# A change to a kernel

A Trainium2 kernel in raw Bass. Each change is traced through the code before it is run; then its result is given, and at the end why.

## The inputs

From the reference program:

~~~python
kernel_name = 'mk_flamingo_gated_d1_seqx_r8_08fc00'
~~~

The reference program's inputs, by name, type and shape:

~~~text
x: float32 [64, 128, 128]
ctx_768: float32 [64, 77, 96]
g_xattn: float32 [1]
g_ffn: float32 [1]
L0_xattn_Wq: float32 [128, 128]
L0_xattn_bq: float32 [128]
L0_xattn_Wk: float32 [96, 128]
L0_xattn_bk: float32 [128]
L0_xattn_Wv: float32 [96, 128]
L0_xattn_bv: float32 [128]
L0_xattn_Wo: float32 [128, 128]
L0_xattn_bo: float32 [128]
L0_ffn_router_w: float32 [32, 128]
L0_ffn_router_bias: float32 [32]
L0_ffn_gate_w: float32 [32, 128, 128]
L0_ffn_up_w: float32 [32, 128, 128]
L0_ffn_down_w: float32 [32, 128, 128]
L0_ffn_sgate_w: float32 [512, 128]
L0_ffn_sup_w: float32 [512, 128]
L0_ffn_sdown_w: float32 [128, 512]
~~~

## The kernel

This version passes the check below. Parts that the changes do not touch are left out, as marked.

~~~python
from contextlib import ExitStack
import concourse.bass as bass
from concourse import mybir
F32 = mybir.dt.float32
BF16 = mybir.dt.bfloat16
U32 = mybir.dt.uint32
I32 = mybir.dt.int32
ALU = mybir.AluOpType
ACT = mybir.ActivationFunctionType
AX_X = mybir.AxisListType.X
B, T, D = 64, 128, 128
NKV, CKV = 77, 96
NH = 16
HD = D // NH
CLAMP = 10000.0
EPS = 1e-5
E, H = 32, 128
TOPK = 4
HS = 512
NS = HS // 128
TOKENS = B * T
CHUNKS = B // 4
EARLY = 2
MID = 8
ROW = D + 2
STRIDE = TOKENS + 128
DUMMY = E * STRIDE
XROWS = DUMMY + 128
TILES = 288
U3 = 18
X_PARTS = (2, 14, 16, 32)
TG = TILES // U3
EAT = 20
TW = EAT + U3 + 2
EHALF = 12
PER = 2
UNIT_AT = (6, 14)
PADS_SP = 16
NOWHERE = 1 << 20
C_ID, C_TRI, C_ONE, C_IOTA, C_EOFF, C_T, C_DEST, C_STEP, C_PADD, C_P, C_MASK, C_IND, C_TIND, C_END = (
    0, 128, 256, 384, 416, 448, 468, 472, 476, 477, 478, 482, 490, 498)
W_Q, W_O, W_R, W_SG, W_SU, W_SD, W_END = 0, 128, 256, 288, 800, 1312, 1824
V_RB, V_BO, V_BQ, V_GX, V_GF, V_END = 0, 32, 160, 161, 162, 163
GH = 4
NG = NH // GH
GK = GH * NKV
CH = GK // 128
TAIL = GK - 128 * CH
FILLS = NG * CH // 4 + 1
GC = GH * HD + GH
GS = 4 * GC
def build(nc, x, ctxT, wkv, wts, vecs, consts, gu, dn, out):
    x_rows = nc.dram_tensor("x_rows", (XROWS, ROW), F32).ap()
    y_rows = nc.dram_tensor("y_rows", (TOKENS * TOPK, D), F32).ap()
    tab_dram = nc.dram_tensor("tab_dram", (TG, TW), I32).ap()
    with ExitStack() as stack:
        def sb(name, shape, dt=F32):
            return stack.enter_context(nc.sbuf_tensor(name, shape, dt))
        def sem(name):
            return stack.enter_context(nc.semaphore(name))
        def sems(name, n=2):
            return [sem(f"{name}{i}") for i in range(n)]
        cst = sb("cst", [128, C_END])
        w = sb("w", [128, W_END])
        vec = sb("vec", [128, V_END])
        wkv_sb = sb("wkv_sb", [CKV + 1, 2 * D])
        w_gu = sb("w_gu", [128, E * 2 * H])
        w_dn = sb("w_dn", [128, E * D])
        x_all = sb("x_all", [128, B * D])
        x2T_all = sb("x2T_all", [128, TOKENS])
        x2T = sb("x2T", [128, T])
        tg = sb("tg", [128, 2])
        eps = sb("eps", [128, 1])
# ... lines 74 to 78 left out
        ident = cst[:, C_ID:C_ID + 128]
# ... lines 80 to 132 left out
        row2 = sb("row2", [128, U3])
        tab = sb("tab", [128, TW], I32)
        basei = sb("basei", [1, E], I32)
        tab_sb = sb("tab_sb", [1, TG * TW], I32)
        pad = sb("pad", [128, ROW])
        xin = sb("xin", [128, U3, ROW])
        xT = sb("xT", [128, 2, 128])
        sg = sb("sg", [128, 2, H])
        h = sb("h", [128, 2, H])
        hT = sb("hT", [128, 2, 128])
        y_sb = sb("y_sb", [128, U3, D])
        ssg = sb("ssg", [128, 2, 512])
        hs = sb("hs", [128, 2, 512])
        yld = w_gu[:, 0:16 * TOPK * D].rearrange("p (s q k d) -> p s q k d", s=4, q=4, k=TOPK)
        ps = stack.enter_context(nc.psum_tensor("ps", [128, 8, 512], F32))
        bank = [ps[:, i, :] for i in range(8)]
        ps_p, ps_o, ps_f, ps_b = bank[4:8]
        ps_xT, ps_gu, ps_hT, ps_dn, ps_g, ps_u, ps_y = bank[0], bank[1:3], bank[3], bank[4], bank[5], bank[6], bank[7]
        ov = ps[:, 5:7, :].rearrange("p b n -> p (b n)")[:, 0:NG * GS].rearrange("p (g c) -> p g c", c=GS)
        s_cst, s_w, s_vec, s_wkv, s_moe = sem("s_cst"), sem("s_w"), sem("s_vec"), sem("s_wkv"), sem("s_moe")
        s_x = sems("s_x", 4)
        s_zero, s_tg, s_eps, s_bq, s_b2g = (sem(n) for n in ("s_zero", "s_tg", "s_eps", "s_bq", "s_b2g"))
        s_tri, s_base0, s_dest0, s_pad = sem("s_tri"), sem("s_base0"), sem("s_dest0"), sem("s_pad")
        ctx_in, sent = sems("ctx_in"), sems("sent")
        names = ("st1_d mv1_d lv1_d rs1_d xc_d xn_d xnT_p xnT_d kv_p kv_d q_p q_d vt_p vt_d s_p mx_d mxc_d diff_d relu_d "
                 "pt_p pt_d pv_p rden_d on_d oT_p oT_d y_p xb_d x1_d st2_d mv2_d lv2_d rs2_d x2_d x2T_p x2T_d x2Ta_d "
                 "lg_p lg_d top_d ntop_d idx_d idxf_d oh_d pre_p pos_d base_d prod_d slotf_d slot_d e4_d "
                 "rse_d gate_d pidx_d dest_d")
        S = {n: sem(n) for n in names.split()}
        (st1_d, mv1_d, lv1_d, rs1_d, xc_d, xn_d, xnT_p, xnT_d, kv_p, kv_d, q_p, q_d, vt_p, vt_d, s_p, mx_d, mxc_d, diff_d,
         relu_d, pt_p, pt_d, pv_p, rden_d, on_d, oT_p, oT_d, y_p, xb_d, x1_d, st2_d, mv2_d, lv2_d, rs2_d,
         x2_d, x2T_p, x2T_d, x2Ta_d, lg_p, lg_d, top_d, ntop_d, idx_d, idxf_d, oh_d, pre_p, pos_d, base_d, prod_d,
         slotf_d, slot_d, e4_d, rse_d, gate_d, pidx_d, dest_d) = S.values()
        t_step, t_tab, t_store, t_load, t_padded, t_padded2, t_basei = (sem(n) for n in (
            "t_step", "t_tab", "t_store", "t_load", "t_padded", "t_padded2", "t_basei"))
        xin_in, y_sent = sems("xin_in", U3), sems("y_sent", U3)
        xT_p, xT_d, gu_p, sg_d, h_d, hT_p, hT_d, dn_p, y_d = (sems(n, PER) for n in (
            "xT_p", "xT_d", "gu_p", "sg_d", "h_d", "hT_p", "hT_d", "dn_p", "y_d"))
        yld_in, out_sent = sems("yld_in", 4), sems("out_sent")
        sg_p, ssg_d, hs_d, sy_p, take_d, acc_d = (sem(n) for n in ("sg_p", "ssg_d", "hs_d", "sy_p", "take_d", "acc_d"))
        def need(eng, s, count):
            if not isinstance(count, int) or count > 0:
                eng.wait_ge(s, count)
        passed = sem("passed")
        half_d = sem("half_d")
        def need_first(eng, s, count):
            need(eng, s, count)
            if not isinstance(count, int):
                eng.sem_inc(passed, 1)
        def pipeline(eng, step):
            for i in range(-2, 4):
                step(i, i % 2, lambda k, i=i: 0 <= i + k < B)
            with eng.Fori(1, B // 4 - 1) as j:
                for u in range(4):
                    step(4 * j + u, u % 2, lambda k: True)
            for i in range(B - 4, B + 3):
                step(i, i % 2, lambda k, i=i: 0 <= i + k < B)
        def upto(m, u, each, slots=2):
            return each * ((m - u) // slots) if isinstance(m, int) else each // slots * (m - u)
        def counts(eng, j, last=0, dma=False):
            per_body, each = (1, 16) if dma else (U3 // PER, 1)
            return [None] * dma + [each * (per_body * j + k) if isinstance(j, int) else eng.to_reg(each * (per_body * j + k))
                    for k in range(0 if dma else -1, last + 1)]
        def tile_done(eng, places, n, u):
            need(eng, places[u % len(places)], n[u // len(places) + 2])
        def after(ins, places, n, u):
            count = n[u // len(places) + 2]
            return ins._wait_ge(places[u % len(places)], count)
        def bodies(body, fori):
            body(0, 0, 0, first=True)
            body(1, 0, 1)
            with fori(1, MID - 1) as c:
                body(2 * c, c, 0)
                body(2 * c + 1, c, 1)
            body(TG - 2, MID - 1, 0)
            body(TG - 1, MID - 1, 1, last=True)
        def numbers(eng, numbers_sb, at, n, top):
            return nc.values_load_multi_w_load_instructions(
                numbers_sb[0:1, bass.ds(at, n)], engines=[eng.engine], min_val=0, max_val=top,
                skip_runtime_bounds_check_because="the table is computed within its bounds")[1]
        block = stack.enter_context(nc.Block())
        @block.sync
        def _(sp):
            xv = x.rearrange("b t d -> t b d")
            def load_x(q):
                first, n = sum(X_PARTS[:q]), X_PARTS[q]
                sp.dma_start(x_all[:, first * D:(first + n) * D].rearrange("p (b d) -> p b d", d=D),
                             xv[:, first:first + n, :]).then_inc(s_x[q], 16)
            def load_ctx(m, u):
                sp.dma_start(ctx_sb[:, u, :], ctxT[:, bass.ds(m * NKV, NKV)]).then_inc(ctx_in[u], 16)
            load_x(0)
            sp.dma_start(vec[:, :], vecs).then_inc(s_vec, 16)
# ... lines 225 to 229 left out
            load_x(1)
            sp.wait_ge(s_pad, 3)
            sp.dma_start(x_rows[DUMMY:DUMMY + 128, :], pad[:, :]).then_inc(t_padded, 16)
            half = E * H
            later = {0: lambda: load_x(2),
                     1: lambda: load_x(3),
                     2: lambda: sp.dma_start(w_gu[:, 0:half], gu[:, 0:half]).then_inc(s_moe, 16),
                     3: lambda: sp.dma_start(w_gu[:, half:], gu[:, half:]).then_inc(s_moe, 16),
                     B - 4: lambda: sp.dma_start(w[:, W_SG:], wts[:, W_SG:]).then_inc(s_moe, 16),
                     B - 3: lambda: sp.dma_start(w_dn[:, :], dn).then_inc(s_moe, 16)}
            def step(i, u, has):
                if has(2) and not (isinstance(i, int) and i < 0):
                    need(sp, kv_p, i + 1)
                    load_ctx(i + 2, u)
                if isinstance(i, int) and i in later:
                    later[i]()
            pipeline(sp, step)
            sp.wait_ge(t_basei, 1)
            def paddings(e):
                for first in numbers(sp, basei, 4 * e, 4, XROWS - 128):
                    sp.dma_start(x_rows[bass.ds(first, 128), :], pad[:, :]).then_inc(t_padded, 16)
            with sp.Fori(0, 2) as e:
                paddings(e)
            sp.wait_ge(t_tab, 2)
            sp.dma_start(tab_dram, tab[0:TG, :]).then_inc(t_store, 16)
            with sp.Fori(2, PADS_SP // 4) as e:
                paddings(e)
            sp.wait_ge(t_store, 16)
            sp.dma_start(tab_sb[:, :], tab_dram.rearrange("(o n) k -> o (n k)", o=1)).then_inc(t_load, 16)
            sp.wait_ge(t_load, 16)
            sp.wait_ge(t_padded, 16 * (PADS_SP + 1))
            sp.wait_ge(t_padded2, 16 * (E - PADS_SP))
            for u in range(2):
                sp.wait_ge(sent[u], 64 * (B // 2))
            def load_tiles(j):
                firsts = numbers(sp, tab_sb, j * TW, U3, XROWS - 128)
                for u in range(U3):
                    need(sp, y_sent[u], 16 * j)
                    sp.dma_start(xin[:, u, :], x_rows[bass.ds(firsts[u], 128), :]).then_inc(xin_in[u], 16)
            load_tiles(0)
            with sp.Fori(1, TG) as j:
                load_tiles(j)
            for u in range(U3):
                sp.wait_ge(y_sent[u], 16 * TG)
            yv = y_rows.rearrange("(t p k) d -> p t (k d)", p=T, k=TOPK)
            outv = out.rearrange("b t d -> t b d")
            def load_y(c, v):
                if c >= 4:
                    sp.wait_ge(acc_d, c - 3)
                sp.dma_start(yld[:, v, :, :, :].rearrange("p q k d -> p q (k d)"),
                             yv[:, 4 * c:4 * c + 4, :]).then_inc(yld_in[v], 16)
            def store(c, v):
                sp.wait_ge(acc_d, c + 1)
                sp.dma_start(outv[:, 4 * c:4 * c + 4, :],
                             x_all[:, 4 * c * D:4 * (c + 1) * D].rearrange("p (q d) -> p q d", d=D)).then_inc(
                                 out_sent[v], 16)
# ... lines 286 to 294 left out
        def _(pool):
            pool.wait_ge(s_cst, 16)
            nc.gpsimd.tensor_copy(dest[:, 1, :], cst[:, C_DEST:C_DEST + TOPK]).then_inc(s_dest0, 1)
            nc.gpsimd.memset(pad[:, :], 0.0).then_inc(s_pad, 1)
            pool.wait_ge(s_pad, 1)
# ... lines 300 to 302 left out
            def step(i, u, has):
                o = 1 - u
                if isinstance(i, int) and i in (-2, 0, 3):
                    for q in {-2: (0,), 0: (1,), 3: (2, 3)}[i]:
                        pool.wait_ge(s_x[q], 16)
                if has(0):
                    need_first(pool, xn_d, i + 1)
                    xi = x_all[:, bass.ds(i * D, D)]
                    nc.gpsimd.tensor_tensor(xi, xi, bias2[:, :], ALU.add).then_inc(xb_d, 1)
                if has(2):
                    m = i + 2
                    need(pool, rs1_d, m + 1)
                    need(pool, xnT_p, m - 1)
                    need_first(pool, xn_d, m)
                    nc.gpsimd.tensor_tensor(xc[:, :], x_all[:, bass.ds(m * D, D)],
                                            mv1[:, u, 0:1].broadcast_to([128, D]), ALU.subtract).then_inc(xc_d, 1)
                    need(pool, xc_d, m + 1)
                    nc.gpsimd.tensor_tensor(xn[:, u, :], xc[:, :], rs1[:, u:u + 1].broadcast_to([128, D]),
                                            ALU.mult).then_inc(xn_d, 1)
                if has(-3):
                    m, v = i - 3, o
                    need(pool, pos_d, m + 1)
                    nc.gpsimd.tensor_tensor(prod[:, :, :], onehot[:, :, :],
                                            pos[:, :].unsqueeze(1).broadcast_to([128, TOPK, E]),
                                            ALU.mult).then_inc(prod_d, 1)
                    need(pool, sent[v], upto(m, v, 64))
                    need_first(pool, dest_d, m)
                    nc.gpsimd.tensor_copy(payload[:, v, :, D:D + 1].rearrange("p k o -> p (k o)").bitcast(U32),
                                          dest[:, 1 - v, :]).then_inc(pidx_d, 1)
                    need(pool, pidx_d, m + 1)
                    nc.gpsimd.tensor_tensor(dest[:, v, :], dest[:, 1 - v, :], cst[:, C_STEP:C_STEP + TOPK],
                                            ALU.add).then_inc(dest_d, 1)
                    need_first(pool, slot_d, m + 1)
                    for k in range(TOPK):
                        nc.gpsimd.indirect_dma_start(
                            x_rows, bass.IndirectOffsetOnAxis(ap=slot[:, v, k:k + 1], axis=0),
                            payload[:, v, k, :], None).then_inc(sent[v], 16)
            pipeline(pool, step)
            def scatter(n, u):
                if u % 2 == 0:
                    need_first(pool, y_d[(u + 1) % PER], n[(u + 1) // PER + 2])
                nc.gpsimd.indirect_dma_start(
                    y_rows, bass.IndirectOffsetOnAxis(ap=xin[:, u, D:D + 1].bitcast(U32), axis=0), y_sb[:, u, :], None,
                    bounds_check=TOKENS * TOPK - 1, oob_is_err=False).then_inc(y_sent[u], 16)
            with pool.Fori(0, TG) as j:
                n = counts(pool, j, U3 // PER)
# ... lines 349 to 351 left out
        def _(act):
# ... lines 353 to 359 left out
            def step(i, u, has):
                o = 1 - u
                def relu(n):
                    p = prob[:, u, 2 * n:2 * n + 2, 0:128 * CH]
                    need(act, diff_d, 2 * i + n + 1)
                    nc.scalar.activation(p, p, ACT.Relu, scale=-1.0).then_inc(relu_d, 1)
                def relu_tails():
                    need(act, diff_d, 2 * i)
                    need(act, pt_p, FILLS * (i - 1))
                    nc.scalar.activation(ptail[:, o, :, 0:TAIL], prob[:, o, :, 128 * CH:GK], ACT.Relu,
                                         scale=-1.0).then_inc(relu_d, 1)
                def fill(f):
                    n = 4 if f < FILLS - 1 else NG // 2
                    need(act, pt_p, FILLS * (i - 1) + f + 1)
                    need(act, pv_p, FILLS * (i - 2) + f + 1)
                    nc.scalar.activation(pT[:, f, 0:n, :].rearrange("p a b -> p (a b)"), ps_p[:, 0:n * T], ACT.Exp,
                                         scale=-1.0).then_inc(pt_d, 1)
# ... lines 377 to 387 left out
                if has(1):
                    need(act, xnT_p, i + 2)
                    need(act, q_p, i)
                    nc.scalar.copy(xnT[:, o, :], ps_f[:, 0:T]).then_inc(xnT_d, 1)
                if has(-2):
                    need(act, oT_p, i - 1)
                    need(act, y_p, i - 2)
                    nc.scalar.copy(oT[:, :], ps_b[:, 0:T]).then_inc(oT_d, 1)
                if has(-3):
                    need(act, ntop_d, i - 2)
# ... lines 398 to 431 left out
                if has(-2):
                    need(act, x2T_p, i - 1)
                    need(act, lg_p, i - 2)
                    nc.scalar.copy(x2T[:, :], ps_b[:, 0:T]).then_inc(x2T_d, 1)
                    nc.scalar.copy(x2T_all[:, bass.ds((i - 2) * T, T)], ps_b[:, 0:T]).then_inc(x2Ta_d, 1)
            pipeline(act, step)
            nc.scalar.preload_act_table(ACT.Silu)
            def ssilu(n, u):
                need(act, sg_p, 2 * n + 1)
                need(act, hs_d, n - 1)
                nc.scalar.activation(ssg[:, u % 2, :], bank[u % 2][:, :], ACT.Silu).then_inc(ssg_d, 1)
            act.wait_ge(t_basei, 1)
            for n in range(4 * EARLY):
                if n % 2 == 0:
                    firsts = numbers(act, basei, PADS_SP + 2 * n, 4, XROWS - 128)
                for first in firsts[2 * (n % 2):2 * (n % 2) + 2]:
                    act.dma_start(x_rows[bass.ds(first, 128), :], pad[:, :]).then_inc(t_padded2, 16)
                ssilu(n, n % 4)
            def evac(n, u):
                tile_done(act, xT_p, n, u)
                nc.scalar.copy(xT[:, u % 2, :], ps_xT[:, 0:128]).then_inc(xT_d[u % PER], 1)
            def silu(n, u):
                tile_done(act, gu_p, n, u)
                nc.scalar.activation(sg[:, u % 2, :], ps_gu[u % 2][:, 0:H], ACT.Silu).then_inc(sg_d[u % PER], 1)
            def h_turned(n, u):
                tile_done(act, hT_p, n, u)
                nc.scalar.copy(hT[:, u % 2, :], ps_hT[:, 0:128]).then_inc(hT_d[u % PER], 1)
            def mixed_silu(j, k):
                unit = 4 * (EARLY + j) + k
                need(act, sg_p, 2 * unit + 1)
                need(act, hs_d, unit - 1)
                nc.scalar.activation(ssg[:, k % 2, :], ps_g[:, :], ACT.Silu).then_inc(ssg_d, 1)
            def body(j, c, half, first=False, last=False):
                n = counts(act, j, U3 // PER + 1)
                for u in range(U3):
                    silu(n, u)
                    if not (first and u == 0):
                        h_turned(n, u - 1)
                    if not (last and u >= U3 - 2):
                        evac(n, u + 2)
                    if u in UNIT_AT:
                        mixed_silu(c, 2 * half + UNIT_AT.index(u))
            for u in range(2):
                evac(counts(act, 0, 1), u)
            bodies(body, act.Fori)
            h_turned(counts(act, TG - 1, U3 // PER), U3 - 1)
            with act.Fori(EARLY + MID, CHUNKS) as j:
                for u in range(4):
                    ssilu(4 * j + u, u)
        @block.vector
        def _(dve):
            nc.vector.memset(ptail[:, :, :, :], 0.0).then_inc(s_zero, 1)
# ... lines 484 to 500 left out
            dve.wait_ge(s_tg, 1)
            nc.vector.tensor_scalar(bias2[:, :], vec[:, V_BO:V_BO + D], tg[:, 0:1], None, ALU.mult).then_inc(s_b2g, 1)
            dve.wait_ge(s_base0, 1)
            mask = cst[:, C_MASK:C_MASK + GH].unsqueeze(1).unsqueeze(3).broadcast_to([128, 2, GH, NKV])
            def step(i, u, has):
# ... lines 506 to 514 left out
                if has(2):
                    m = i + 2
                    nc.vector.bn_stats(st1[:, u, :], x_all[:, bass.ds(m * D, D)]).then_inc(st1_d, 1)
                if has(-2):
                    need(dve, rden_d, i - 1)
                    need(dve, oT_p, i - 2)
                    nc.vector.tensor_tensor(
                        o_sb[:, :].rearrange("p (g a d) -> p g a d", a=GH, d=HD),
                        ov[:, :, 0:GH * HD].rearrange("p g (a d) -> p g a d", a=GH),
                        rden[:, :].rearrange("p (g a) -> p g a", a=GH).unsqueeze(3).broadcast_to([128, NG, GH, HD]),
                        ALU.mult).then_inc(on_d, 1)
                if has(2):
                    need(dve, xn_d, i + 1)
                    need_first(dve, st1_d, i + 3)
                    nc.vector.bn_aggr(mv1[:, u, :], st1[:, u, :]).then_inc(mv1_d, 1)
                def maxima(n):
                    need(dve, s_p, 2 * i + n + 1)
                    nc.vector.reduce_max(mx[:, 2 * GH * n:2 * GH * (n + 1)].rearrange("p (g a) -> p g a", a=GH),
                                         ps[:, 2 * n:2 * n + 2, 0:GK].rearrange("p g (a k) -> p g a k", k=NKV),
                                         AX_X).then_inc(mx_d, 1)
                if has(0):
                    maxima(0)
                if has(1):
# ... lines 538 to 540 left out
                    nc.vector.tensor_tensor(
                        kvbd[:, o, :, :, :],
                        ps_f[:, 0:2 * NKV].rearrange("p (n k) -> p n k", n=2).unsqueeze(2).broadcast_to(
                            [128, 2, GH, NKV]), mask, ALU.mult).then_inc(kv_d, 1)
                if has(-3):
                    need(dve, lg_p, i - 2)
                    nc.vector.tensor_tensor(lg[:, :], ps_b[:, 0:E], vec[:, V_RB:V_RB + E], ALU.add).then_inc(lg_d, 1)
                if has(-3):
# ... lines 549 to 552 left out
                    need(dve, top_d, m + 1)
                    nc.vector.tensor_scalar(ntop[:, :], top[:, 0:1], -1.0, None, ALU.mult).then_inc(ntop_d, 1)
                    nc.vector.max_index(idx[:, :], top[:, :], lg[:, :]).then_inc(idx_d, 1)
                if has(0):
                    maxima(1)
                if has(-3):
                    need(dve, idx_d, i - 2)
                    nc.vector.tensor_copy(idxf[:, :], idx[:, 0:TOPK]).then_inc(idxf_d, 1)
                if has(0):
                    need(dve, mx_d, 2 * i + 2)
# ... lines 563 to 571 left out
                def difference(n):
                    nc.vector.scalar_tensor_tensor(
                        out=prob[:, u, 2 * n:2 * n + 2, :].rearrange("p g (a k) -> p g a k", a=GH),
                        in0=ps[:, 2 * n:2 * n + 2, 0:GK].rearrange("p g (a k) -> p g a k", k=NKV), scalar=-CLAMP,
                        in1=mxc[:, 2 * GH * n:2 * GH * (n + 1)].rearrange("p (g a) -> p g a", a=GH).unsqueeze(
                            3).broadcast_to([128, 2, GH, NKV]),
                        op0=ALU.max, op1=ALU.subtract).then_inc(diff_d, 1)
                if has(-2):
                    need(dve, y_p, i - 1)
                    need(dve, xb_d, i - 1)
                    nc.vector.scalar_tensor_tensor(out=xi, in0=ps_b[:, 0:D], scalar=tg[:, 0:1], in1=xi,
                                                   op0=ALU.mult, op1=ALU.add).then_inc(x1_d, 1)
                if has(0):
                    need(dve, mxc_d, i + 1)
# ... lines 586 to 605 left out
                if has(-2):
# ... lines 607 to 609 left out
                    nc.vector.tensor_scalar(payload[:, u, :, 0:D], xi.unsqueeze(1).broadcast_to([128, TOPK, D]),
                                            mv2[:, 0:1], rs2[:, :], ALU.subtract, ALU.mult).then_inc(x2_d, 1)
                if has(-3):
                    m, v = i - 3, o
# ... lines 614 to 616 left out
                    nc.vector.tensor_scalar(payload[:, v, :, D + 1:ROW].rearrange("p k o -> p (k o)"), e4[:, :], rse4[:, :], tg[:, 1:2],
                                            ALU.mult, ALU.mult).then_inc(gate_d, 1)
                    need(dve, slotf_d, m + 1)
                    nc.vector.tensor_copy(slot[:, v, :], slotf[:, :]).then_inc(slot_d, 1)
            pipeline(dve, step)
            def shared_hidden(n, u):
                need(dve, ssg_d, n + 1)
                need(dve, sg_p, 2 * n + 2)
                need(dve, sy_p, 4 * (n - 1))
                nc.vector.tensor_tensor(hs[:, u % 2, :], ssg[:, u % 2, :], bank[2 + u % 2][:, :],
                                        ALU.mult).then_inc(hs_d, 1)
            def take(c):
                for q in range(4):
                    xq = x_all[:, bass.ds((4 * c + q) * D, D)]
                    need(dve, sy_p, 16 * c + 12 + q + 1)
                    nc.vector.scalar_tensor_tensor(out=xq, in0=bank[4 + q][:, 0:D], scalar=tg[:, 1:2], in1=xq,
                                                   op0=ALU.mult, op1=ALU.add).then_inc(take_d, 1)
            steps = [0]
            def link(ins):
                steps[0] += 1
                ins.then_inc(t_step, 1)
                dve.wait_ge(t_step, steps[0])
# ... lines 639 to 655 left out
            link(nc.vector.reduce_sum(et[:, :], past[:, :, :], AX_X))
            nc.vector.tensor_scalar(tab[:, EAT:TW], et[:, :], float(E - 1), None, ALU.min).then_inc(t_tab, 1)
            shared_hidden(0, 0)
            half = [128, U3, E]
# ... lines 660 to 669 left out
            for n in range(1, 4 * EARLY):
                shared_hidden(n, n % 4)
                if n % 4 == 0:
                    take(n // 4 - 1)
            take(EARLY - 1)
            def hidden(n, u):
                tile_done(dve, sg_d, n, u)
                nc.vector.tensor_tensor(h[:, u % 2, :], sg[:, u % 2, :], ps_gu[u % 2][:, H:2 * H],
                                        ALU.mult).then_inc(h_d[u % PER], 1)
            def result(n, u):
                tile_done(dve, dn_p, n, u)
                nc.vector.tensor_scalar(y_sb[:, u % U3, :], ps_dn[:, 0:D], xin[:, u % U3, D + 1:ROW], None,
                                        ALU.mult).then_inc(y_d[u % PER], 1)
            def mixed_hidden(j, k):
                unit = 4 * (EARLY + j) + k
                need(dve, ssg_d, unit + 1)
                need(dve, sg_p, 2 * unit + 2)
                need(dve, sy_p, 4 * (unit - 1))
                nc.vector.tensor_tensor(hs[:, k % 2, :], ssg[:, k % 2, :], ps_u[:, :], ALU.mult).then_inc(hs_d, 1)
            def mixed_take(j):
                c = EARLY + j
                xs = x_all[:, bass.ds(c * 4 * D, 4 * D)]
                need(dve, sy_p, 16 * c + 16)
                nc.vector.scalar_tensor_tensor(out=xs, in0=ps_y[:, :], scalar=tg[:, 1:2], in1=xs,
                                               op0=ALU.mult, op1=ALU.add).then_inc(take_d, 4)
            def body(j, c, half, first=False, last=False):
                n = counts(dve, j, U3 // PER)
                for u in range(U3):
                    hidden(n, u)
                    if not (first and u < 2):
                        result(n, u - 2)
                    if u - 2 in UNIT_AT:
                        mixed_hidden(c, 2 * half + UNIT_AT.index(u - 2))
                if half:
                    mixed_take(c)
            bodies(body, dve.Fori)
            for u in range(2):
                result(counts(dve, TG), u - 2)
            def combine(c):
                dve.wait_ge(yld_in[c % 4], 16 * (c // 4 + 1))
                dve.wait_ge(take_d, 4 * (c + 1))
                xs = x_all[:, 4 * c * D:4 * (c + 1) * D].rearrange("p (q d) -> p q d", d=D)
                two, one = yld[:, c % 4, :, 0:2, :], yld[:, c % 4, :, 0, :]
                nc.vector.tensor_tensor(two, two, yld[:, c % 4, :, 2:4, :], ALU.add).then_inc(half_d, 1)
                dve.wait_ge(half_d, 2 * c + 1)
                nc.vector.tensor_tensor(one, one, yld[:, c % 4, :, 1, :], ALU.add).then_inc(half_d, 1)
                dve.wait_ge(half_d, 2 * c + 2)
                nc.vector.tensor_tensor(xs, xs, one, ALU.add).then_inc(acc_d, 1)
# ... lines 718 to 730 left out
        def _(pe):
# ... lines 732 to 737 left out
            def step(i, u, has):
# ... lines 739 to 772 left out
                def keys_values():
                    if has(1):
                        m = i + 1
                        need(pe, ctx_in[o], upto(m, o, 16) + 16)
                        need(pe, vt_d, m)
                        for n in range(2):
                            r = nc.tensor.matmul(ps_f[:, n * NKV:(n + 1) * NKV], wkv_sb[:, n * D:(n + 1) * D], ctx_sb[:, o, :],
                                                 start=True, stop=True)
                        r.then_inc(kv_p, 1)
# ... lines 782 to 792 left out
                if has(-3):
                    need(pe, x2_d, i - 2)
                    need(pe, base_d, i - 3)
                    nc.tensor.transpose(ps_b[:, 0:T], payload[:, o, 0, 0:D], ident).then_inc(x2T_p, 1)
                keys_values()
                if has(-1):
                    turn(0)
                if has(-3):
                    need(pe, x2Ta_d, i - 2)
                    nc.tensor.matmul(ps_b[:, 0:E], x2T[:, :], w[:, W_R:W_R + E], start=True,
                                     stop=True).then_inc(lg_p, 1)
                if has(1):
                    need(pe, kv_d, i + 2)
                    need(pe, xn_d, i + 2)
                    nc.tensor.transpose(ps_f[:, 0:T], xn[:, o, :], ident).then_inc(xnT_p, 1)
                if has(-2):
                    need(pe, on_d, i - 1)
                    need(pe, lg_d, i - 2)
                    nc.tensor.transpose(ps_b[:, 0:T], o_sb[:, :], ident).then_inc(oT_p, 1)
                if has(-1):
                    turn(1)
                if has(1):
                    need(pe, xnT_d, i + 2)
                    nc.tensor.matmul(ps_f[:, 0:T], w[:, W_Q:W_Q + D], xnT[:, o, :], start=True,
                                     stop=True).then_inc(q_p, 1)
                if has(-2):
                    need(pe, oT_d, i - 1)
                    nc.tensor.matmul(ps_b[:, 0:D], oT[:, :], w[:, W_O:W_O + D], start=True, stop=True).then_inc(y_p, 1)
                if has(-1):
                    context(0)
# ... lines 823 to 847 left out
            def shared_up(c, n, u):
                need(pe, ssg_d, n - 1)
                need(pe, hs_d, n - 1)
                for which, (at, bk) in enumerate(((W_SG, u % 2), (W_SU, 2 + u % 2))):
                    nc.tensor.matmul(bank[bk][:, :], w[:, at + 128 * u:at + 128 * (u + 1)],
                                     x2T_all[:, bass.ds(c * 512, 512)], start=True, stop=True).then_inc(sg_p, 1)
            def shared_down(n, u):
                need(pe, hs_d, n + 1)
                for q in range(4):
                    if u == 0:
                        need(pe, take_d, n - 4 + q + 1)
                    nc.tensor.matmul(bank[4 + q][:, 0:D], hs[:, u % 2, q * 128:(q + 1) * 128],
                                     w[:, W_SD + 128 * u:W_SD + 128 * (u + 1)], start=u == 0,
                                     stop=u == NS - 1).then_inc(sy_p, 1)
            pe.wait_ge(s_moe, 64)
            pe.wait_ge(base_d, B)
            pe.wait_ge(x2Ta_d, B)
            shared_up(0, 0, 0)
            for n in range(1, 4 * EARLY):
                shared_up(n // 4, n, n % 4)
                shared_down(n - 1, (n - 1) % 4)
            shared_down(4 * EARLY - 1, 3)
            pe.wait_ge(take_d, 4 * EARLY)
            pe.wait_ge(t_load, 16)
            def turn_x(n16, n, u):
                if u > 0:
                    tile_done(pe, xT_d, n, u - 1)
                after(nc.tensor.transpose(ps_xT[:, 0:128], xin[:, u % U3, 0:D], ident),
                      xin_in, n16, u).then_inc(xT_p[u % PER], 1)
            def gate_up(n, u, e):
                after(nc.tensor.matmul(ps_gu[u % 2][:, 0:2 * H], xT[:, u % 2, :], w_gu[:, bass.ds(e * (2 * H), 2 * H)],
                                       start=True, stop=True), xT_d, n, u).then_inc(gu_p[u % PER], 1)
            def turn_h(n, u):
                after(nc.tensor.transpose(ps_hT[:, 0:128], h[:, u % 2, :], ident),
                      h_d, n, u).then_inc(hT_p[u % PER], 1)
            def down(n, u, e):
                tile_done(pe, y_d, n, u - 1)
                after(nc.tensor.matmul(ps_dn[:, 0:D], hT[:, u % 2, :], w_dn[:, bass.ds(e * D, D)], start=True,
                                       stop=True), hT_d, n, u).then_inc(dn_p[u % PER], 1)
            def units(j, k):
                unit = 4 * (EARLY + j) + k
                return unit if isinstance(unit, int) else pe.to_reg(unit)
            def mixed_gate(j, k):
                unit = units(j, k)
                nc.tensor.matmul(ps_g[:, :], w[:, W_SG + 128 * k:W_SG + 128 * (k + 1)],
                                 x2T_all[:, bass.ds((EARLY + j) * 512, 512)], start=True,
                                 stop=True)._wait_ge(ssg_d, unit).then_inc(sg_p, 1)
            def mixed_up(j, k):
                unit = units(j, k)
                nc.tensor.matmul(ps_u[:, :], w[:, W_SU + 128 * k:W_SU + 128 * (k + 1)],
                                 x2T_all[:, bass.ds((EARLY + j) * 512, 512)], start=True,
                                 stop=True)._wait_ge(hs_d, unit).then_inc(sg_p, 1)
            def mixed_down(j, k):
                unit = 4 * (EARLY + j) + k
                need(pe, hs_d, unit + 1)
                if k == 0:
                    need(pe, take_d, unit)
                for q in range(4):
                    nc.tensor.matmul(ps_y[:, q * D:(q + 1) * D], hs[:, k % 2, q * 128:(q + 1) * 128],
                                     w[:, W_SD + 128 * k:W_SD + 128 * (k + 1)], start=k == 0 and q == 0,
                                     stop=k == NS - 1 and q == 3).then_inc(sy_p, 1)
            def body(j, c, half, first=False, last=False):
                es = numbers(pe, tab_sb, j * TW + EAT, EHALF, E - 1)
                n, n16 = counts(pe, j, U3 // PER + 1), counts(pe, j, 2, dma=True)
                for u in range(U3):
                    gate_up(n, u, es[u + 2])
                    if u in UNIT_AT:
                        mixed_gate(c, 2 * half + UNIT_AT.index(u))
                    if u - 1 in UNIT_AT:
                        mixed_up(c, 2 * half + UNIT_AT.index(u - 1))
                    if not (first and u < 2):
                        down(n, u - 2, es[u])
                    if not (first and u == 0):
                        turn_h(n, u - 1)
                    if not (last and u >= U3 - 2):
                        turn_x(n16, n, u + 2)
                    if u - 3 in UNIT_AT:
                        mixed_down(c, 2 * half + UNIT_AT.index(u - 3))
                    if u == EHALF - 3:
                        es = es + numbers(pe, tab_sb, j * TW + EAT + EHALF, U3 + 2 - EHALF, E - 1)
                if last:
                    n = counts(pe, j, U3 // PER)
                    down(n, U3 - 2, es[U3])
                    turn_h(n, U3 - 1)
                    down(n, U3 - 1, es[U3 + 1])
            for u in range(2):
                turn_x(counts(pe, 0, 1, dma=True), counts(pe, 0, 1), u)
            bodies(body, pe.Fori)
            for u in range(PER):
                pe.wait_ge(y_d[u], TILES // PER)
            pe.wait_ge(take_d, 4 * (EARLY + MID))
            first = 4 * (EARLY + MID)
            shared_up(EARLY + MID, first, 0)
# ... lines 941 to 944 left out
def kernel(**inp):
# ... lines 946 to 948 left out
    def arr(name):
        return np.asarray(inp[name])
    def rep(v):
        return np.broadcast_to(v, (128, v.size))
# ... lines 953 to 980 left out
    gu = np.concatenate([arr("L0_ffn_gate_w"), arr("L0_ffn_up_w")], axis=1).transpose(2, 0, 1).reshape(D, E * 2 * H)
# ... lines 982 to 989 left out
    aps = [nc.dram_tensor(f"in_{k}", v.shape, mybir.dt.from_np(v.dtype), kind="ExternalInput").ap()
           for k, v in ins.items()]
    out = nc.dram_tensor("out", (B, T, D), F32, kind="ExternalOutput").ap()
# ... lines 993 to 996 left out
~~~

## The check

Each version is built for the chip and then run in the instruction-level simulator with its race detector on. The run must end, and the outputs must be finite and agree with the reference within bounds. A version can fail by a data race, a semaphore race, a deadlock, NaN or inf, wrong values, a read of memory that it has not written, or a refusal by the build. The simulator fills memory that was never written with NaN and refuses most reads of bytes that still belong to an earlier tile.

## Change 1, to the kernel above

~~~diff
--- before.py
+++ after.py
@@ -21,7 +21,7 @@
 TOKENS = B * T
 CHUNKS = B // 4
 EARLY = 2
-MID = 8
+MID = 12
 ROW = D + 2
 STRIDE = TOKENS + 128
 DUMMY = E * STRIDE
@@ -34,7 +34,7 @@
 TW = EAT + U3 + 2
 EHALF = 12
 PER = 2
-UNIT_AT = (6, 14)
+UNIT_AT = (1, 5, 9, 13)
 PADS_SP = 16
 NOWHERE = 1 << 20
 C_ID, C_TRI, C_ONE, C_IOTA, C_EOFF, C_T, C_DEST, C_STEP, C_PADD, C_P, C_MASK, C_IND, C_TIND, C_END = (
@@ -64,7 +64,8 @@
         w = sb("w", [128, W_END])
         vec = sb("vec", [128, V_END])
         wkv_sb = sb("wkv_sb", [CKV + 1, 2 * D])
-        w_gu = sb("w_gu", [128, E * 2 * H])
+        moe = sb("moe", [128, 16 * TOPK * D])
+        w_t = moe[:, 0:U3 * 2 * H].rearrange("p (u c) -> p u c", u=U3)
         w_dn = sb("w_dn", [128, E * D])
         x_all = sb("x_all", [128, B * D])
         x2T_all = sb("x2T_all", [128, TOKENS])
@@ -138,16 +139,15 @@
         xin = sb("xin", [128, U3, ROW])
         xT = sb("xT", [128, 2, 128])
         sg = sb("sg", [128, 2, H])
-        h = sb("h", [128, 2, H])
         hT = sb("hT", [128, 2, 128])
         y_sb = sb("y_sb", [128, U3, D])
         ssg = sb("ssg", [128, 2, 512])
         hs = sb("hs", [128, 2, 512])
-        yld = w_gu[:, 0:16 * TOPK * D].rearrange("p (s q k d) -> p s q k d", s=4, q=4, k=TOPK)
+        yld = moe[:, :].rearrange("p (s q k d) -> p s q k d", s=4, q=4, k=TOPK)
         ps = stack.enter_context(nc.psum_tensor("ps", [128, 8, 512], F32))
         bank = [ps[:, i, :] for i in range(8)]
         ps_p, ps_o, ps_f, ps_b = bank[4:8]
-        ps_xT, ps_gu, ps_hT, ps_dn, ps_g, ps_u, ps_y = bank[0], bank[1:3], bank[3], bank[4], bank[5], bank[6], bank[7]
+        ps_xT, ps_gu, ps_dn, ps_g, ps_u, ps_y = (bank[0], bank[3]), bank[1:3], bank[4], bank[5], bank[6], bank[7]
         ov = ps[:, 5:7, :].rearrange("p b n -> p (b n)")[:, 0:NG * GS].rearrange("p (g c) -> p g c", c=GS)
         s_cst, s_w, s_vec, s_wkv, s_moe = sem("s_cst"), sem("s_w"), sem("s_vec"), sem("s_wkv"), sem("s_moe")
         s_x = sems("s_x", 4)
@@ -166,8 +166,8 @@
         t_step, t_tab, t_store, t_load, t_padded, t_padded2, t_basei = (sem(n) for n in (
             "t_step", "t_tab", "t_store", "t_load", "t_padded", "t_padded2", "t_basei"))
         xin_in, y_sent = sems("xin_in", U3), sems("y_sent", U3)
-        xT_p, xT_d, gu_p, sg_d, h_d, hT_p, hT_d, dn_p, y_d = (sems(n, PER) for n in (
-            "xT_p", "xT_d", "gu_p", "sg_d", "h_d", "hT_p", "hT_d", "dn_p", "y_d"))
+        xT_p, xT_d, gu_p, sg_d, hT_d, dn_p, y_d = (sems(n, PER) for n in (
+            "xT_p", "xT_d", "gu_p", "sg_d", "hT_d", "dn_p", "y_d"))
         yld_in, out_sent = sems("yld_in", 4), sems("out_sent")
         sg_p, ssg_d, hs_d, sy_p, take_d, acc_d = (sem(n) for n in ("sg_p", "ssg_d", "hs_d", "sy_p", "take_d", "acc_d"))
         def need(eng, s, count):
@@ -190,7 +190,7 @@
         def upto(m, u, each, slots=2):
             return each * ((m - u) // slots) if isinstance(m, int) else each // slots * (m - u)
         def counts(eng, j, last=0, dma=False):
-            per_body, each = (1, 16) if dma else (U3 // PER, 1)
+            per_body, each = (1, 32) if dma else (U3 // PER, 1)
             return [None] * dma + [each * (per_body * j + k) if isinstance(j, int) else eng.to_reg(each * (per_body * j + k))
                     for k in range(0 if dma else -1, last + 1)]
         def tile_done(eng, places, n, u):
@@ -199,13 +199,12 @@
             count = n[u // len(places) + 2]
             return ins._wait_ge(places[u % len(places)], count)
         def bodies(body, fori):
-            body(0, 0, 0, first=True)
-            body(1, 0, 1)
-            with fori(1, MID - 1) as c:
-                body(2 * c, c, 0)
-                body(2 * c + 1, c, 1)
-            body(TG - 2, MID - 1, 0)
-            body(TG - 1, MID - 1, 1, last=True)
+            body(0, first=True)
+            with fori(1, MID + 1) as j:
+                body(j, mixed=True)
+            with fori(MID + 1, TG - 1) as j:
+                body(j)
+            body(TG - 1, last=True)
         def numbers(eng, numbers_sb, at, n, top):
             return nc.values_load_multi_w_load_instructions(
                 numbers_sb[0:1, bass.ds(at, n)], engines=[eng.engine], min_val=0, max_val=top,
@@ -233,8 +232,6 @@
             half = E * H
             later = {0: lambda: load_x(2),
                      1: lambda: load_x(3),
-                     2: lambda: sp.dma_start(w_gu[:, 0:half], gu[:, 0:half]).then_inc(s_moe, 16),
-                     3: lambda: sp.dma_start(w_gu[:, half:], gu[:, half:]).then_inc(s_moe, 16),
                      B - 4: lambda: sp.dma_start(w[:, W_SG:], wts[:, W_SG:]).then_inc(s_moe, 16),
                      B - 3: lambda: sp.dma_start(w_dn[:, :], dn).then_inc(s_moe, 16)}
             def step(i, u, has):
@@ -263,8 +260,10 @@
                 sp.wait_ge(sent[u], 64 * (B // 2))
             def load_tiles(j):
                 firsts = numbers(sp, tab_sb, j * TW, U3, XROWS - 128)
+                es = numbers(sp, tab_sb, j * TW + EAT, U3 + 2, E - 1)
                 for u in range(U3):
                     need(sp, y_sent[u], 16 * j)
+                    sp.dma_start(w_t[:, u, :], gu[:, bass.ds(es[u + 2] * (2 * H), 2 * H)]).then_inc(xin_in[u], 16)
                     sp.dma_start(xin[:, u, :], x_rows[bass.ds(firsts[u], 128), :]).then_inc(xin_in[u], 16)
             load_tiles(0)
             with sp.Fori(1, TG) as j:
@@ -449,32 +448,26 @@
                 ssilu(n, n % 4)
             def evac(n, u):
                 tile_done(act, xT_p, n, u)
-                nc.scalar.copy(xT[:, u % 2, :], ps_xT[:, 0:128]).then_inc(xT_d[u % PER], 1)
+                nc.scalar.copy(xT[:, u % 2, :], ps_xT[u % 2][:, 0:128]).then_inc(xT_d[u % PER], 1)
             def silu(n, u):
                 tile_done(act, gu_p, n, u)
                 nc.scalar.activation(sg[:, u % 2, :], ps_gu[u % 2][:, 0:H], ACT.Silu).then_inc(sg_d[u % PER], 1)
-            def h_turned(n, u):
-                tile_done(act, hT_p, n, u)
-                nc.scalar.copy(hT[:, u % 2, :], ps_hT[:, 0:128]).then_inc(hT_d[u % PER], 1)
             def mixed_silu(j, k):
-                unit = 4 * (EARLY + j) + k
+                unit = 4 * (EARLY + j - 1) + k
                 need(act, sg_p, 2 * unit + 1)
                 need(act, hs_d, unit - 1)
                 nc.scalar.activation(ssg[:, k % 2, :], ps_g[:, :], ACT.Silu).then_inc(ssg_d, 1)
-            def body(j, c, half, first=False, last=False):
+            def body(j, first=False, last=False, mixed=False):
                 n = counts(act, j, U3 // PER + 1)
                 for u in range(U3):
                     silu(n, u)
-                    if not (first and u == 0):
-                        h_turned(n, u - 1)
                     if not (last and u >= U3 - 2):
                         evac(n, u + 2)
-                    if u in UNIT_AT:
-                        mixed_silu(c, 2 * half + UNIT_AT.index(u))
+                    if mixed and u in UNIT_AT:
+                        mixed_silu(j, UNIT_AT.index(u))
             for u in range(2):
                 evac(counts(act, 0, 1), u)
             bodies(body, act.Fori)
-            h_turned(counts(act, TG - 1, U3 // PER), U3 - 1)
             with act.Fori(EARLY + MID, CHUNKS) as j:
                 for u in range(4):
                     ssilu(4 * j + u, u)
@@ -674,34 +667,34 @@
             take(EARLY - 1)
             def hidden(n, u):
                 tile_done(dve, sg_d, n, u)
-                nc.vector.tensor_tensor(h[:, u % 2, :], sg[:, u % 2, :], ps_gu[u % 2][:, H:2 * H],
-                                        ALU.mult).then_inc(h_d[u % PER], 1)
+                nc.vector.tensor_tensor(hT[:, u % 2, :], sg[:, u % 2, :], ps_gu[u % 2][:, H:2 * H],
+                                        ALU.mult).then_inc(hT_d[u % PER], 1)
             def result(n, u):
                 tile_done(dve, dn_p, n, u)
                 nc.vector.tensor_scalar(y_sb[:, u % U3, :], ps_dn[:, 0:D], xin[:, u % U3, D + 1:ROW], None,
                                         ALU.mult).then_inc(y_d[u % PER], 1)
             def mixed_hidden(j, k):
-                unit = 4 * (EARLY + j) + k
+                unit = 4 * (EARLY + j - 1) + k
                 need(dve, ssg_d, unit + 1)
                 need(dve, sg_p, 2 * unit + 2)
                 need(dve, sy_p, 4 * (unit - 1))
                 nc.vector.tensor_tensor(hs[:, k % 2, :], ssg[:, k % 2, :], ps_u[:, :], ALU.mult).then_inc(hs_d, 1)
             def mixed_take(j):
-                c = EARLY + j
+                c = EARLY + j - 1
                 xs = x_all[:, bass.ds(c * 4 * D, 4 * D)]
                 need(dve, sy_p, 16 * c + 16)
                 nc.vector.scalar_tensor_tensor(out=xs, in0=ps_y[:, :], scalar=tg[:, 1:2], in1=xs,
                                                op0=ALU.mult, op1=ALU.add).then_inc(take_d, 4)
-            def body(j, c, half, first=False, last=False):
+            def body(j, first=False, last=False, mixed=False):
                 n = counts(dve, j, U3 // PER)
                 for u in range(U3):
-                    hidden(n, u)
                     if not (first and u < 2):
                         result(n, u - 2)
-                    if u - 2 in UNIT_AT:
-                        mixed_hidden(c, 2 * half + UNIT_AT.index(u - 2))
-                if half:
-                    mixed_take(c)
+                    hidden(n, u)
+                    if mixed and u - 2 in UNIT_AT:
+                        mixed_hidden(j, UNIT_AT.index(u - 2))
+                if mixed:
+                    mixed_take(j)
             bodies(body, dve.Fori)
             for u in range(2):
                 result(counts(dve, TG), u - 2)
@@ -859,7 +852,7 @@
                     nc.tensor.matmul(bank[4 + q][:, 0:D], hs[:, u % 2, q * 128:(q + 1) * 128],
                                      w[:, W_SD + 128 * u:W_SD + 128 * (u + 1)], start=u == 0,
                                      stop=u == NS - 1).then_inc(sy_p, 1)
-            pe.wait_ge(s_moe, 64)
+            pe.wait_ge(s_moe, 32)
             pe.wait_ge(base_d, B)
             pe.wait_ge(x2Ta_d, B)
             shared_up(0, 0, 0)
@@ -870,35 +863,34 @@
             pe.wait_ge(take_d, 4 * EARLY)
             pe.wait_ge(t_load, 16)
             def turn_x(n16, n, u):
-                if u > 0:
-                    tile_done(pe, xT_d, n, u - 1)
-                after(nc.tensor.transpose(ps_xT[:, 0:128], xin[:, u % U3, 0:D], ident),
+                if u > 1:
+                    tile_done(pe, xT_d, n, u - 2)
+                after(nc.tensor.transpose(ps_xT[u % 2][:, 0:128], xin[:, u % U3, 0:D], ident),
                       xin_in, n16, u).then_inc(xT_p[u % PER], 1)
-            def gate_up(n, u, e):
-                after(nc.tensor.matmul(ps_gu[u % 2][:, 0:2 * H], xT[:, u % 2, :], w_gu[:, bass.ds(e * (2 * H), 2 * H)],
-                                       start=True, stop=True), xT_d, n, u).then_inc(gu_p[u % PER], 1)
-            def turn_h(n, u):
-                after(nc.tensor.transpose(ps_hT[:, 0:128], h[:, u % 2, :], ident),
-                      h_d, n, u).then_inc(hT_p[u % PER], 1)
+            def gate_up(n, u):
+                after(nc.tensor.matmul(ps_gu[u % 2][:, 0:H], w_t[:, u % U3, 0:H], xT[:, u % 2, :],
+                                       start=True, stop=True), xT_d, n, u)
+                nc.tensor.matmul(ps_gu[u % 2][:, H:2 * H], w_t[:, u % U3, H:2 * H], xT[:, u % 2, :],
+                                 start=True, stop=True).then_inc(gu_p[u % PER], 1)
             def down(n, u, e):
                 tile_done(pe, y_d, n, u - 1)
                 after(nc.tensor.matmul(ps_dn[:, 0:D], hT[:, u % 2, :], w_dn[:, bass.ds(e * D, D)], start=True,
                                        stop=True), hT_d, n, u).then_inc(dn_p[u % PER], 1)
             def units(j, k):
-                unit = 4 * (EARLY + j) + k
+                unit = 4 * (EARLY + j - 1) + k
                 return unit if isinstance(unit, int) else pe.to_reg(unit)
             def mixed_gate(j, k):
                 unit = units(j, k)
                 nc.tensor.matmul(ps_g[:, :], w[:, W_SG + 128 * k:W_SG + 128 * (k + 1)],
-                                 x2T_all[:, bass.ds((EARLY + j) * 512, 512)], start=True,
+                                 x2T_all[:, bass.ds((EARLY + j - 1) * 512, 512)], start=True,
                                  stop=True)._wait_ge(ssg_d, unit).then_inc(sg_p, 1)
             def mixed_up(j, k):
                 unit = units(j, k)
                 nc.tensor.matmul(ps_u[:, :], w[:, W_SU + 128 * k:W_SU + 128 * (k + 1)],
-                                 x2T_all[:, bass.ds((EARLY + j) * 512, 512)], start=True,
+                                 x2T_all[:, bass.ds((EARLY + j - 1) * 512, 512)], start=True,
                                  stop=True)._wait_ge(hs_d, unit).then_inc(sg_p, 1)
             def mixed_down(j, k):
-                unit = 4 * (EARLY + j) + k
+                unit = 4 * (EARLY + j - 1) + k
                 need(pe, hs_d, unit + 1)
                 if k == 0:
                     need(pe, take_d, unit)
@@ -906,29 +898,26 @@
                     nc.tensor.matmul(ps_y[:, q * D:(q + 1) * D], hs[:, k % 2, q * 128:(q + 1) * 128],
                                      w[:, W_SD + 128 * k:W_SD + 128 * (k + 1)], start=k == 0 and q == 0,
                                      stop=k == NS - 1 and q == 3).then_inc(sy_p, 1)
-            def body(j, c, half, first=False, last=False):
+            def body(j, first=False, last=False, mixed=False):
                 es = numbers(pe, tab_sb, j * TW + EAT, EHALF, E - 1)
                 n, n16 = counts(pe, j, U3 // PER + 1), counts(pe, j, 2, dma=True)
                 for u in range(U3):
-                    gate_up(n, u, es[u + 2])
-                    if u in UNIT_AT:
-                        mixed_gate(c, 2 * half + UNIT_AT.index(u))
-                    if u - 1 in UNIT_AT:
-                        mixed_up(c, 2 * half + UNIT_AT.index(u - 1))
                     if not (first and u < 2):
                         down(n, u - 2, es[u])
-                    if not (first and u == 0):
-                        turn_h(n, u - 1)
+                    gate_up(n, u)
+                    if mixed and u in UNIT_AT:
+                        mixed_gate(j, UNIT_AT.index(u))
+                    if mixed and u - 1 in UNIT_AT:
+                        mixed_up(j, UNIT_AT.index(u - 1))
                     if not (last and u >= U3 - 2):
                         turn_x(n16, n, u + 2)
-                    if u - 3 in UNIT_AT:
-                        mixed_down(c, 2 * half + UNIT_AT.index(u - 3))
+                    if mixed and u - 3 in UNIT_AT:
+                        mixed_down(j, UNIT_AT.index(u - 3))
                     if u == EHALF - 3:
                         es = es + numbers(pe, tab_sb, j * TW + EAT + EHALF, U3 + 2 - EHALF, E - 1)
                 if last:
                     n = counts(pe, j, U3 // PER)
                     down(n, U3 - 2, es[U3])
-                    turn_h(n, U3 - 1)
                     down(n, U3 - 1, es[U3 + 1])
             for u in range(2):
                 turn_x(counts(pe, 0, 1, dma=True), counts(pe, 0, 1), u)
~~~

### Trace

1. Hunks in the diff's order.
   - `MID` 8→12 and `UNIT_AT` four entries: the mixed shared-expert units per trip and the chunk split.
   - `w_gu` becomes `moe`, with `w_t` (18 slots of 256 columns) and `yld` as views of it.
   - `h` goes; `ps_hT` goes; `ps_xT` becomes banks 0 and 3.
   - `h_d`, `hT_p` go.
   - `counts(dma=True)` steps by 32.
   - `bodies`: first trip, mixed loop, plain loop, last trip.
   - SP: the two `w_gu` loads go; `load_tiles` reads experts and loads `w_t`, on `xin_in[u]`.
   - ACT: `evac` reads alternating banks; `h_turned` goes; chunk index is `j - 1`.
   - DVE: `hidden` writes `hT` and signals `hT_d`; `result` moves ahead of `hidden`.
   - PE: `s_moe` 64→32; `turn_x` lags two; `gate_up` is two matmuls; `turn_h` goes; `down` moves first.

2. Trips and chunks. `TG = 288/18 = 16`. `body(0)` is plain, `fori(1, MID + 1)` gives j=1..12 mixed, `fori(MID + 1, TG - 1)` gives 13 and 14, then 15. All 16 are covered once. The chunk is `EARLY + j - 1`: j=1 gives 2, j=12 gives 13. ACT's remainder starts at `EARLY + MID` = 14 and ends at 15, so the 16 chunks are complete. `unit` is 8 at j=1,k=0 and 55 at j=12,k=3; PE then uses `first = 56`. No gap.

3. `moe`: 16·4·128 = 8192 columns, and `w_gu` had 32·256 = 8192. `w_t` takes 18·256 = 4608 of them. Space falls by `h`. Does `load_y` overwrite a live `w_t`? SP first runs `sp.wait_ge(y_sent[u], 16 * TG)` for every u, so all tiles are scattered. Closed.

4. Layout of the new product. `matmul(ps_gu[..][:, 0:H], w_t[:, u % U3, 0:H], xT)` is `w_t.T @ xT`: K=D on partitions, output [H, 128 tokens]. The second is the up half, since `gu` concatenates gate then up on axis 1 per expert and transposes D to the front. `hT = sg * up` is [H, tokens], already what `down` wants as stationary, giving [tokens, D]. Dropping `turn_h` is consistent. Both matmuls start in one bank; the Trainium skill's PSUM page says `first_mm` clears bits, not data, and neither region accumulates, so the gate columns survive.

5. Expert numbers. SP loads 20 numbers at `j * TW + EAT` and uses `es[u + 2]`, the index the old `gate_up` used. The greatest slice is 31·256+256 = 8192, inside `gu`. PE's `down` at step u uses `es[u]` for tile u-2. With 12 loaded, u≤11 is served, and eight more arrive at u=9. The last trip uses `es[18]`, `es[19]` of 20. In bounds.

6. `xin_in[u]` now takes two DMAs of 16 per trip. `n16 = [None, 32j, 32(j+1), 32(j+2)]`. Tile 2 waits 32(j+1), tile 18 (next trip's 0) waits 32(j+2). Prologue `counts(pe, 0, 1, dma=True)` is [None, 0, 32], index 2 is 32. Can partial increments of two DMAs meet a wait early? The total of 32 needs both in full, and the next pair is issued only after `need(sp, y_sent[u], 16 * j)`. The DMA page warns about shared semaphores where a later DMA fills an earlier wait; here no later DMA can be in flight. Closed.

7. Who orders the `w_t` read? `turn_x(u)` waits for 32, then PE's `gate_up(u)` follows and itself waits `xT_d`. For the overwrite: `gate_up(u)` → `gu_p` → `silu` → `sg_d` → `hidden` → `hT_d` → `down` → `dn_p` → `result` → `y_d` → scatter → `y_sent[u]` → SP. The even scatter waits for the odd tile's `y_d`, which covers both. Closed.

8. `ps_xT` banks. `turn_x(u+2)` waits `xT_d` of tile u: at j=1,u=0, n[2]=10, the tenth even tile. That is `evac` of the same bank. The prologue's tiles 0 and 1 use banks 0 and 3; bank 3's last earlier reader is `shared_hidden(7)`, and `shared_down(7)` waited `hs_d` 8. Bank 0's silu reads precede that too. No collision.

9. `ps_gu[u%2]` and `sg`. PE step u issues `down(u-2)` first; it waits `hT_d` of u-2, so `hidden(u-2)` has read both `sg` and the bank, and `silu(u-2)` came before. Then `gate_up(u)` writes. The first matmul carries no increment; the second's `gu_p` serves for both, since the TensorE page states MATMULs start and complete in program order. `evac(u+2)` overwrites `xT[u%2]` after `silu(u)` waited that `gu_p`. Closed.

10. `hT` write after read: DVE step u runs `result(u-2)`, waiting `dn_p` of u-2, then `hidden(u)` into `hT[u%2]`. Matmul `down(u-2)` has finished. In trip 0, u=0,1 have no earlier reader. At a boundary, u=0: `down(-2)` uses slot 0, `hT_d[0]` ≥ 9j, and `tile_done(y_d, n, -3)` gives 9j-1 on place 1, tile 15's count. Right.

11. Does the reordering make a cycle? PE step u needs `hidden(u-2)` (DVE step u-2) and `result(u-3)` (DVE step u-1's start). That result needs `down(u-3)`, PE step u-1. DVE step u needs `down(u-2)` then `silu(u)`, both from PE step u before its mixed work. ACT's `evac(u+2)` needs `turn_x(u+2)` at PE step u, which needs `evac(u)` from ACT step u-2. All go backward.

12. Mixed units: gate at 1,5,9,13, up one later, hidden two later, down three later (4,8,12,16). `mixed_up` for unit waits `hs_d` ≥ unit, the previous unit's hidden at DVE step 3, 7 or 11, before PE step 6, 10, 14. `mixed_down` at step 4 waits `hs_d` from DVE step 3, which needs only PE step 3. At k=0 it waits `take_d` ≥ unit: 8 at j=1 after the early takes, 12 at j=2 after `mixed_take(1)`, whose `sy_p` 48 comes from PE step 16 of trip 1. Banks 5, 6, 7 are apart from 0 to 4.

13. Prefetch: `turn_x` of tiles 18 and 19 at PE steps 16 and 17 needs SP to have loaded next-trip slots 0 and 1, which need tiles 0 and 1 scattered, results at DVE steps 2 and 3. Progress holds.

14. Index lengths: PE and ACT `counts(..., 10)` have 12 entries, greatest index used 11 (`evac` of 19). DVE's 11 entries are used to 10. The final `result` uses [143,144] at index 1. Fine.

15. `s_moe` 32: only the `w[:, W_SG:]` and `w_dn` loads printed remain, 16 each. Lines that are left out in the late DVE and PE remainder cannot be checked against the new `MID`; the printed ACT loop uses `EARLY + MID`.

16. Registers: SP now holds 18 addresses and 20 expert numbers in one body, while PE splits its 20 by `EHALF`. Is there a limit? The Trainium skill does not say. This stays an unclosed build risk, not a found fault.

17. Weighing: no unordered access, count mismatch or cycle appears in the printed lines. The riskiest new access is SP's overwrite of `w_t[:, u, :]`, closed by `need(sp, y_sent[u], 16 * j)`. Register pressure on SP is the leading residual, then the unseen remainder loops. A pass is expected.

Verdict before the run: it passes the check (chance of passing: 77 in 100).

### Result

The version passed the check. It also gave the right result on a Trainium2 chip.

## Why change 1 passed

A near version failed with a data race:

~~~text
PsumBankConflict: PSUM bank conflict (core 0): Activation READ(ps) and the earlier PE WRITE(ps) both use PSUM bank 1, partitions 0-31, and nothing orders them: the earlier instruction is PE instruction #2868 and engine Activation is only synchronized with PE instructions through #2867.
Prior Instruction I-5236 :  PE Matmult out=[dt.float32@ps_set+640:[[4096, 128], [1, 128]]] in=[dt.float32@xT_set:[[256, 128], [1, 128]], dt.float32@moe_set+128:[[8192, 128], [1, 128]]] start_tensor_calc=True stop_tensor_calc=True tile_size=(128, 128) tile_position=(0, 0)  update:S[up_p0]++1
[cut]
~~~

From that version to this one:

~~~diff
--- before.py
+++ after.py
@@ -167,6 +167,6 @@
             "t_step", "t_tab", "t_store", "t_load", "t_padded", "t_padded2", "t_basei"))
         xin_in, y_sent = sems("xin_in", U3), sems("y_sent", U3)
-        xT_p, xT_d, gate_p, up_p, sg_d, hT_d, dn_p, y_d = (sems(n, PER) for n in (
-            "xT_p", "xT_d", "gate_p", "up_p", "sg_d", "hT_d", "dn_p", "y_d"))
+        xT_p, xT_d, gu_p, sg_d, hT_d, dn_p, y_d = (sems(n, PER) for n in (
+            "xT_p", "xT_d", "gu_p", "sg_d", "hT_d", "dn_p", "y_d"))
         yld_in, out_sent = sems("yld_in", 4), sems("out_sent")
         sg_p, ssg_d, hs_d, sy_p, take_d, acc_d = (sem(n) for n in ("sg_p", "ssg_d", "hs_d", "sy_p", "take_d", "acc_d"))
@@ -451,5 +451,5 @@
                 nc.scalar.copy(xT[:, u % 2, :], ps_xT[u % 2][:, 0:128]).then_inc(xT_d[u % PER], 1)
             def silu(n, u):
-                tile_done(act, gate_p, n, u)
+                tile_done(act, gu_p, n, u)
                 nc.scalar.activation(sg[:, u % 2, :], ps_gu[u % 2][:, 0:H], ACT.Silu).then_inc(sg_d[u % PER], 1)
             def mixed_silu(j, k):
@@ -668,5 +668,4 @@
             def hidden(n, u):
                 tile_done(dve, sg_d, n, u)
-                tile_done(dve, up_p, n, u)
                 nc.vector.tensor_tensor(hT[:, u % 2, :], sg[:, u % 2, :], ps_gu[u % 2][:, H:2 * H],
                                         ALU.mult).then_inc(hT_d[u % PER], 1)
@@ -871,7 +870,7 @@
             def gate_up(n, u):
                 after(nc.tensor.matmul(ps_gu[u % 2][:, 0:H], w_t[:, u % U3, 0:H], xT[:, u % 2, :],
-                                       start=True, stop=True), xT_d, n, u).then_inc(gate_p[u % PER], 1)
+                                       start=True, stop=True), xT_d, n, u)
                 nc.tensor.matmul(ps_gu[u % 2][:, H:2 * H], w_t[:, u % U3, H:2 * H], xT[:, u % 2, :],
-                                 start=True, stop=True).then_inc(up_p[u % PER], 1)
+                                 start=True, stop=True).then_inc(gu_p[u % PER], 1)
             def down(n, u, e):
                 tile_done(pe, y_d, n, u - 1)
~~~

The easiest place to break was the split of `gate_up` into two matmuls that write one PSUM bank: gate in `ps_gu[u % 2][:, 0:H]`, up in `ps_gu[u % 2][:, H:2 * H]`. The scalar engine's `silu` reads only the first half, so starting it after the gate matmul looks safe. It is not: the Trainium skill's page on PSUM says two engines collide per bank and quadrant even at disjoint columns.

The near version did that. Its gate matmul raised `gate_p`, and `silu` began with `tile_done(act, gate_p, n, u)`. The message names the PE write at `ps_set+640`, which is bank 1 at column 128 (the up half), updating `up_p0`, and an Activation read of bank 1 synchronized only through PE `#2867`, one before the write `#2868`. The read is likely `silu`'s.

In the passing version the gate matmul has no increment. Only the up matmul has `.then_inc(gu_p[u % PER], 1)`, and `silu` waits on `tile_done(act, gu_p, n, u)`. The TensorE page states that MATMULs start and complete in program order, so this one count covers both writes. `hidden` then waits for `sg_d`, so the vector engine reads the bank after both matmuls and after `silu`.

The trace in hindsight. The forecast was right. Step 9 decided it: "the second's `gu_p` serves for both", backed by matmul completion order, is the line the near version lacked. It did not spell out that reading the gate half alone would collide with the up write in the same bank, and step 17 ranked the overwrite of `w_t` as riskier. 

The pass settles, for the build and the simulator, step 16's doubt about registers on SP and step 15's about the left-out remainder lines, both of which had been left open and named in step 17 as the residual risks. The separate chip run also gave the right result.

To carry over. When one matmul is split into two that write halves of the same PSUM bank, check that any other engine reading either half waits for the later matmul, or that the later matmul waits for that read, since disjoint columns of one bank and quadrant still collide.
